# A change to a kernel

A Trainium2 kernel in raw Bass. Each change is traced through the code before it is run; then its result is given, and at the end why.

## The inputs

The reference program's inputs, by name, type and shape:

~~~text
x: float32 [8, 100, 1024]
ctx_4096: float32 [8, 361, 1024]
mask_1x1xSxS2_ff0: float32 [1, 1, 100, 361]
g_xattn: float32 [2]
g_ffn: float32 [2]
L0_xattn_Wq: float32 [1536, 1024]
L0_xattn_Wk: float32 [384, 1024]
L0_xattn_Wv: float32 [384, 1024]
L0_xattn_Wo: float32 [1024, 1536]
L0_ffn_W: float32 [1024, 1024]
L0_ffn_b: float32 [1024]
L0_ffn_Wq: float32 [256, 1024]
L0_ffn_Wk: float32 [256, 1024]
L0_ffn_A: float32 [8, 16, 1024]
L0_ffn_Bm: float32 [8, 1024, 16]
L1_xattn_Wq: float32 [4096, 1024]
L1_xattn_Wk: float32 [1024, 1024]
L1_xattn_Wv: float32 [1024, 1024]
L1_xattn_Wo: float32 [1024, 4096]
L1_xattn_q_norm_w: float32 [128]
L1_xattn_k_norm_w: float32 [128]
L1_ffn_W_res: float32 [16, 1024]
L1_ffn_W_pre: float32 [4, 1024]
L1_ffn_W_post: float32 [4, 1024]
L1_ffn_H_res_base: float32 [4, 4]
L1_ffn_H_pre_base: float32 [4]
L1_ffn_H_post_base: float32 [4]
L1_ffn_gate: float32 [1]
L1_ffn_W_branch: float32 [256, 256]
~~~

## The kernel

This version passes the check below. Parts that the changes do not touch are left out, as marked.

~~~python
from contextlib import ExitStack
import concourse.bass as bass
from concourse import mybir
F32 = mybir.dt.float32
F32R = mybir.dt.float32r
ALU = mybir.AluOpType
ACT = mybir.ActivationFunctionType
AX = mybir.AxisListType
P = 128
B, S, D = 8, 100, 1024
T = B * S
HT = T // 2
NC = D // P
# ... lines 14 to 25 left out
def allocators(nc, stack, stage):
    def sb(name, shape, dtype=F32):
        return stack.enter_context(nc.sbuf_tensor(f"{stage}_{name}", shape, dtype))
# ... lines 29 to 31 left out
    def sem(name):
        sems.append(nc.alloc_semaphore(f"{stage}_{name}"))
        return sems[-1]
# ... lines 35 to 42 left out
def project_context_layer1(nc, io, scratch):
# ... lines 44 to 47 left out
    RAW, OUTS, CTX = 4, 4, 3
    HEAD = 2
    ROW_BANKS = 6
    NW = 2 * NC
    with ExitStack() as stack:
        sb, ps, sem = allocators(nc, stack, "context1")
# ... lines 54 to 83 left out
        consts = sem("consts")
# ... lines 85 to 87 left out
        squared = sem("squared")
        summed = sem("summed")
        rooted = sem("rooted")
# ... lines 91 to 301 left out
            def bank_free(m):
                if m >= ROW_BANKS:
                    pe.wait_ge(bank_read, m - ROW_BANKS + 1)
# ... lines 305 to 336 left out
def project_layer0(nc, io, scratch, tokens, ln_hi, ln_lo):
    RING = 6
# ... lines 339 to 342 left out
    PAIRS = NC // 2
    with ExitStack() as stack:
        sb, ps, sem = allocators(nc, stack, "context0")
# ... lines 346 to 355 left out
        square = sb("square", [P, 2, 2, HT])
        root = sb("root", [P, HT])
        rstd = sb("rstd", [P, HT])
        mean_w = sb("mean_w", [P, P])
# ... lines 360 to 369 left out
        consts = sem("consts")
        mean_done = sem("mean_done")
        centred_done = sem("centred_done")
        squared = sem("squared")
        pair_read = sem("pair_read")
        rooted = sem("rooted")
        rstd_done = sem("rstd_done")
        normed = sem("normed")
        ln_hi_done = sem("ln_hi_done")
        ln_lo_done = sem("ln_lo_done")
# ... lines 380 to 392 left out
        def half(a, s, k):
            return a[:, 2 * k:2 * k + 2, s * HT:(s + 1) * HT]
# ... lines 395 to 478 left out
            def squares(s):
                for k in range(PAIRS):
                    act.wait_ge(centred_done, s * PAIRS + k + 1)
                    if k >= 2 or s:
                        act.wait_ge(pair_read, s * PAIRS + k - 1)
                    act.activation(square[:, k % 2], half(tokens, s, k), ACT.Square).then_inc(squared, 1)
            def roots(s):
                act.wait_ge(pair_read, (s + 1) * PAIRS)
                if s:
                    act.wait_ge(rstd_done, s)
                act.activation(root[:], ps_norm[:, s, :HT], ACT.Sqrt, bias=eps[:]).then_inc(rooted, 1)
            def round_normed(s):
                for k in range(PAIRS):
                    act.wait_ge(normed, s * PAIRS + k + 1)
                    act.activation(half(ln_hi, s, k), half(tokens, s, k), ACT.Copy).then_inc(ln_hi_done, 1)
# ... lines 494 to 527 left out
            def centre(s):
                dve.wait_ge(mean_done, s + 1)
                mean = ps_norm[:, s:s + 1, :HT].to_broadcast([P, 2, HT])
                for k in range(PAIRS):
                    dve.tensor_tensor(half(tokens, s, k), half(tokens, s, k), mean, ALU.subtract
                                      ).then_inc(centred_done, 1)
# ... lines 534 to 543 left out
            def remainder(s):
                for k in range(PAIRS):
                    dve.wait_ge(ln_hi_done, s * PAIRS + k + 1)
                    dve.tensor_tensor(half(ln_lo, s, k), half(tokens, s, k), half(ln_hi, s, k).bitcast(F32),
                                      ALU.subtract).then_inc(ln_lo_done, 1)
# ... lines 549 to 591 left out
            def bank_free(m):
                if m >= RING:
                    pe.wait_ge(bank_read, m - RING + 1)
            def mean(s):
                pe.wait_ge(x_load[s], 16)
                for c in range(NC):
                    mm = pe.matmul(ps_norm[:, s, :HT], mean_w[:], tokens[:, c, s * HT:(s + 1) * HT],
                                   start=(c == 0), stop=(c == NC - 1))
                mm.then_inc(mean_done, 1)
# ... lines 601 to 636 left out
def attend(nc, io, scratch, tokens, ln_hi, ln_lo, layer):
    G, HD = (G0, HD0) if layer == 0 else (G1, HD1)
    ROWS = [real_rows(kc) for kc in range(KC)] + ([S] if layer == 0 else [])
    NK, NCH = sum(ROWS), len(ROWS)
    NKE = NK + 1
# ... lines 642 to 644 left out
    SCALE = float(HD) ** -0.5
    HB = B // 2
    NU = 2 * G * HB
    QT = HG * HD // P
    REST = P - HD
    NQ = 2 * G * QT
    LEAD = 2 * QT
    Q_COPIES = O_COPIES = 1
    if layer == 0:
        Q_COPIES, O_COPIES = 2, 1 + QT
# ... lines 655 to 660 stand in the diff
        w_hi = sb("w_hi", [P, SPLIT, D], F32R)
        w_lo = sb("w_lo", [P, SPLIT, D], F32R)
# ... lines 663 to 676 left out
        exp_sum = sb("exp_sum", [S, P_SLOTS, HG])
# ... lines 678 to 685 stand in the diff
            square_hi = sb("square_hi", [HD, HT], F32R)
# ... lines 687 to 693 left out
        ps_gemm = ps("ps_gemm", [P, 2, BANK])
# ... lines 695 to 708 left out
        gemm_done = sem("gemm_done")
        q_read = sem("q_read")
        q_lo_done = sem("q_lo_done")
        o_read = sem("o_read")
# ... lines 713 to 727 left out
        q_sum_copied = sem("q_sum_copied")
# ... lines 729 to 734 stand in the diff
        block = stack.enter_context(nc.Block())
        def query_of(u):
            if layer == 1:
                n = u + LEAD - 1 if u else NQ
            elif u % HB == 0:
                return None
            else:
                n = QT * (u // HB + 2) + u % HB - 1
            return n if n < NQ else None
        tiles = [("q", n) for n in range(LEAD)]
        for u in range(NU):
            if u >= HB:
                tiles.append(("o", u - HB))
            if query_of(u) is not None:
# ... lines 749 to 755 stand in the diff
        def batch(u):
# ... lines 757 to 767 left out
        def output_tiles(u):
            if u == NU:
                return [place["o", v] for v in range(NU - HB, NU)]
            return [place["o", u - HB]] if HB <= u < NU else []
        def query_tiles(u):
# ... lines 773 to 782 stand in the diff
                kind, n = tiles[j]
# ... lines 784 to 833 left out
        def _(pool):
# ... lines 835 to 838 left out
            if layer == 1:
                pool.memset(eps[:], RMS_EPS * HD).then_inc(consts, 1)
                pool.memset(pick_raw[:], 0.0).then_inc(consts, 1)
                pool.wait_ge(consts, 4)
# ... lines 843 to 848 stand in the diff
                pool.wait_ge(consts, CONSTS - 1)
                pool.tensor_tensor(head_pick[:], pick_raw[:], one[:HD].unsqueeze(2).to_broadcast([HD, HG, HG]), ALU.mult
                                   ).then_inc(consts, 1)
            pool.wait_ge(consts, CONSTS)
            def weights(j):
                pool.wait_ge(w_load[j % RAW], (j // RAW + 1) * 16)
                if j >= SPLIT:
                    kind, n = tiles[j - SPLIT]
# ... lines 857 to 884 left out
            def squares(n):
# ... lines 886 to 890 left out
                pool.tensor_tensor(square_hi[:], q_square[:], one[:HD].to_broadcast([HD, HT]), ALU.mult
                                   ).then_inc(square_split, 1)
# ... lines 893 to 898 stand in the diff
                if j >= SPLIT - 1:
                    squares(j - SPLIT + 1)
                if j == LEAD - 3:
# ... lines 902 to 906 left out
            for u in range(NU):
# ... lines 908 to 910 left out
                split_keys(u + 3)
# ... lines 912 to 921 stand in the diff
            act.wait_ge(consts, CONSTS)
            def exps(u, pair):
                if u >= NU:
                    return
                slot = u % P_SLOTS
                act.wait_ge(maxed, 2 * u + pair + 1)
# ... lines 928 to 936 left out
            def normalise(u):
# ... lines 938 to 944 left out
            def copy_q(n):
# ... lines 946 to 956 left out
                if layer == 0:
                    act.activation(q_hi[:, i % 2, h], ps_gemm[:HD, bank, :HT], ACT.Copy, scale=SCALE).then_inc(q_read, 1)
                    act.activation(q_hi[h * REST:(h + 1) * REST, i % 2, HG - 1], ps_gemm[HD:P, bank, :HT], ACT.Copy,
                                   scale=SCALE).then_inc(q_read, 1)
# ... lines 961 to 967 left out
            def roots(i):
                act.wait_ge(r_turned, i + 1)
                if i >= 2:
                    act.wait_ge(r_ready, i - 1)
                act.activation(q_root[:, i % 2], ps_sum[:S, 0:HB * HG].rearrange("p (b h) -> p b h", h=HG), ACT.Sqrt,
                               bias=eps[:S]).then_inc(r_rooted, 1)
            def copy_turn(u, kc):
                act.wait_ge(turned, u * NCH + kc + 1)
# ... lines 976 to 981 stand in the diff
                    copy_sums(0)
                    roots(0)
                if n == LEAD - 3:
# ... lines 985 to 990 left out
            for u in range(NU):
# ... lines 992 to 1003 left out
                if i >= 2 and k == 0:
                    act.wait_ge(gemm_done, gemm_at["o", (i - 1) * HB - 1, 1] + 1)
                act.activation(o_hi[:HD, i % 2, :, k * S:(k + 1) * S],
                               ps_out[:HD, :QT * S].rearrange("p (h t) -> p h t", h=QT), ACT.Copy).then_inc(o_hi_done, 1)
                if layer == 0:
                    for t in range(QT):
                        act.activation(o_hi[HD:P, i % 2, t, k * S:(k + 1) * S],
                                       ps_out[t * REST:(t + 1) * REST, QT * S:HG * S], ACT.Copy).then_inc(o_hi_done, 1)
# ... lines 1012 to 1017 stand in the diff
            def split(j):
                if j < SPLIT:
                    dve.wait_ge(w_first_done, j + 1)
                else:
                    dve.wait_ge(w_hi_done, j - SPLIT + 1)
                dve.tensor_tensor(w_flat(w_lo, j % SPLIT, j), w_flat(w_raw, j % RAW, j),
                                  w_flat(w_hi, j % SPLIT, j).bitcast(F32), ALU.subtract).then_inc(w_lo_done, 1)
# ... lines 1025 to 1061 left out
            def invert(u):
                if u >= NU:
                    return
                slot = u % P_SLOTS
                dve.wait_ge(exped, (u + 1) * HG)
                dve.reciprocal(exp_inv[:, slot], exp_sum[:, slot]).then_inc(inverted, 1)
# ... lines 1068 to 1070 left out
            def remainder_turn(u, kc):
                dve.wait_ge(turn_hi_done, u * NCH + kc + 1)
                dve.tensor_tensor(pt_lo[:ROWS[kc], kc], ps_turn[:ROWS[kc], kc % 2, :HG * S], pt_hi[:ROWS[kc], kc].bitcast(F32),
                                  ALU.subtract).then_inc(turn_lo_done, 1)
            def accumulate(u, half):
                n = 2 * u + half
                m, at = 2 * (u % HB) + half, tokens_of(u)
                dve.wait_ge(gemm_done, gemm_at["o", u, half] + 1)
                if n >= NC:
# ... lines 1080 to 1085 stand in the diff
                remainder_q(j - SPLIT)
                split(j)
            remainder_q(LEAD - 3)
# ... lines 1089 to 1097 left out
            for u in range(NU):
# ... lines 1099 to 1119 left out
                if layer == 0:
                    for t in range(QT):
                        dve.tensor_tensor(o_lo[HD:P, i % 2, t, k * S:(k + 1) * S],
                                          ps_out[t * REST:(t + 1) * REST, QT * S:HG * S],
                                          o_hi[HD:P, i % 2, t, k * S:(k + 1) * S].bitcast(F32), ALU.subtract
                                          ).then_inc(o_lo_done, 1)
# ... lines 1126 to 1131 stand in the diff
                for half in range(2):
                    accumulate(u, half)
                if u == NU - HB:
                    split(place["o", NU - 1])
        @block.tensor
        def _(pe):
            pe.wait_ge(consts, CONSTS)
            def bank_free(n):
                if n >= 2:
# ... lines 1141 to 1148 stand in the diff
                        mm = pe.matmul(out, left[a](c), right[b](c), start=(c == 0 and a == b == 0),
                                       stop=(c == chunks - 1 and a == 1))
                mm.then_inc(gemm_done, 1)
            def queries(n):
                if n is None:
                    return
# ... lines 1155 to 1160 stand in the diff
                        (lambda c: ln_hi[:, c, tk], lambda c: ln_lo[:, c, tk]))
            def outputs(u, half):
                j, at, i = place["o", u], gemm_at["o", u, half], u // HB
# ... lines 1164 to 1166 left out
                bank_free(at)
                hi, lo = w_view(w_hi, j), w_view(w_lo, j)
# ... lines 1169 to 1174 stand in the diff
                i, h = n // HB, n % HB
# ... lines 1176 to 1234 left out
            for u in range(NU):
# ... lines 1236 to 1250 left out
                if u == NU - 1:
                    outputs(u - HB, 1)
# ... lines 1253 to 1258 stand in the diff
def middle(nc, io, tokens, ln_hi, ln_lo):
    E, DK, R = 8, 32, 16
    EC = E * DK // P
    EXPERTS = P // DK
    QK = 2 * EC
    TILES = QK + 1 + NC
    NJ = 2 * TILES
    RAW, SPLIT, EARLY = 3, 4, 3
    HB = B // 2
    PAIRS = NC // 2
    with ExitStack() as stack:
        sb, ps, sem = allocators(nc, stack, "middle")
# ... lines 1271 to 1273 left out
        bm_raw = sb("bm_raw", [P, D])
        bm_hi = sb("bm_hi", [P, D], F32R)
        bm_lo = sb("bm_lo", [P, D], F32R)
        centred = sb("centred", [P, 2, NC, HT])
        square = sb("square", [P, NC, HT])
        total4 = sb("total4", [P, PAIRS, HT])
# ... lines 1280 to 1295 left out
        mean_w = sb("mean_w", [P, P])
        eps = sb("eps", [P, 1])
        one = sb("one", [P, 1])
        gate_in = sb("gate_in", [P, 1])
        gate = sb("gate", [P, 1])
        bias = sb("bias", [P, NC])
        gated_bias = sb("gated_bias", [P, NC])
        ps_gemm = ps("ps_gemm", [P, BANKS, BANK])
        ps_mean = ps("ps_mean", [P, 2, BANK])
        ps_var = ps("ps_var", [P, BANK])
        ps_side = ps("ps_side", [P, BANK])
        w_load = [sem("w_load0"), sem("w_load1"), sem("w_load2")]
        side_load = sem("side_load")
        bm_load = sem("bm_load")
# ... lines 1310 to 1312 left out
        bm_hi_done = sem("bm_hi_done")
        bm_lo_done = sem("bm_lo_done")
        consts = sem("consts")
        gated = sem("gated")
# ... lines 1317 to 1323 left out
        o_read = sem("o_read")
# ... lines 1325 to 1331 left out
        summed = sem("summed")
        mean_done = sem("mean_done")
        centred_done = sem("centred_done")
        squared = sem("squared")
        squares_summed = sem("squares_summed")
        var_done = sem("var_done")
        rooted = sem("rooted")
        rstd_done = sem("rstd_done")
        normed = sem("normed")
        ln_hi_done = sem("ln_hi_done")
        ln_lo_done = sem("ln_lo_done")
# ... lines 1343 to 1357 stand in the diff
                if j >= RAW:
                    sp.wait_ge(w_lo_done, j - RAW + 1)
                sp.dma_start(w_raw[:, j % RAW], io["wf"][j % TILES].rearrange("p (c n) -> p c n", c=NC)
# ... lines 1361 to 1369 left out
        def _(pool):
# ... lines 1371 to 1378 left out
            for c in range(EC):
                for e in range(EXPERTS):
                    at = c * EXPERTS + e
# ... lines 1382 to 1384 left out
            def weights(j):
# ... lines 1386 to 1390 left out
                pool.tensor_tensor(w_hi[:, j % SPLIT], w_raw[:, j % RAW], one[:].unsqueeze(2).to_broadcast([P, NC, P]),
# ... lines 1392 to 1403 stand in the diff
            weights(EARLY + 3)
# ... lines 1405 to 1408 left out
        def _(act):
            act.wait_ge(consts, CONSTS)
            def squares(n, k):
                act.wait_ge(centred_done, n * PAIRS + k + 1)
                if n and k == 0:
                    act.wait_ge(var_done, n)
                act.activation(square[:, 2 * k:2 * k + 2], centred_pair(n, k), ACT.Square).then_inc(squared, 1)
            def roots(n):
                act.wait_ge(var_done, n + 1)
                if n:
                    act.wait_ge(rstd_done, n)
# ... lines 1420 to 1426 stand in the diff
                    act.wait_ge(k_read, EC * s)
                act.activation(q[:, c], ps_gemm[:, (TILES * s + c) % BANKS, :HT], ACT.Copy).then_inc(q_read, 1)
            def copy_h(s):
                act.wait_ge(main_done, TILES * s + QK + 1)
                act.activation(h[:], ps_gemm[:, (TILES * s + QK) % BANKS, :HT], ACT.Copy).then_inc(h_read, 1)
            def exps(s):
                act.wait_ge(softmax, SOFTMAX * s + 2)
                act.activation(weight[:], shifted[:], ACT.Exp, scale=float(DK) ** -0.5).then_inc(exped, 1)
            def round_wh(s):
                act.wait_ge(wh_done, s + 1)
                if s:
                    act.wait_ge(out_done, NC * s)
                act.activation(wh_hi[:], wh[:], ACT.Copy).then_inc(wh_hi_done, 1)
            for j in range(EARLY):
                act.wait_ge(w_load[j % RAW], 16)
# ... lines 1442 to 1482 stand in the diff
                if j >= NJ:
# ... lines 1484 to 1487 left out
                    dve.wait_ge(w_hi_done, j - EARLY + 1)
# ... lines 1489 to 1502 stand in the diff
                dve.tensor_tensor(square[:, 0:2], square[:, 0:2], square[:, 2:4], ALU.add).then_inc(squares_summed, 1)
                dve.wait_ge(squares_summed, done + 2)
# ... lines 1505 to 1512 stand in the diff
                dve.reciprocal(rstd[:], root[:]).then_inc(rstd_done, 1)
                dve.wait_ge(rstd_done, n + 1)
                dve.wait_ge(squared, (n + 1) * PAIRS)
            def normalise(n, k):
                dve.tensor_tensor(centred_pair(n, k), centred_pair(n, k), rstd[:].unsqueeze(1).to_broadcast([P, 2, HT]),
# ... lines 1518 to 1524 stand in the diff
                dve.wait_ge(q_read, EC * s + c + 1)
                dve.wait_ge(main_done, j + 1)
                dve.tensor_tensor(qk[:, c], ps_gemm[:, j % BANKS, :HT], q[:, c], ALU.mult).then_inc(k_read, 1)
            def maxima(s):
                score = ps_side[:S, 0:HB * E].rearrange("p (b e) -> p b e", e=E)
                dve.wait_ge(scored, s + 1)
                dve.tensor_reduce(neg_max[:], score, AX.X, ALU.max, negate=True).then_inc(softmax, 1)
                dve.wait_ge(softmax, SOFTMAX * s + 1)
                dve.tensor_tensor(shifted[:], score, neg_max[:].unsqueeze(2).to_broadcast([S, HB, E]), ALU.add
                                  ).then_inc(softmax, 1)
            def gating(s):
# ... lines 1536 to 1546 left out
            def weigh(s):
                dve.wait_ge(weight_turned, s + 1)
                dve.wait_ge(h_read, s + 1)
                dve.tensor_tensor(wh[:], ps_side[:, :HT], h[:], ALU.mult).then_inc(wh_done, 1)
                dve.wait_ge(wh_hi_done, s + 1)
                dve.tensor_tensor(wh_lo[:], wh[:], wh_hi[:].bitcast(F32), ALU.subtract).then_inc(wh_lo_done, 1)
            def accumulate(s, m):
                if m == 0:
                    dve.wait_ge(biased, (s + 1) * PAIRS)
                dve.wait_ge(out_done, NC * s + m + 1)
                bank = (TILES * s + QK + 1 + m) % BANKS
                dve.scalar_tensor_tensor(tokens[:, m, half(s)], ps_gemm[:, bank, :HT], gate[:], tokens[:, m, half(s)],
# ... lines 1559 to 1645 stand in the diff
                j = TILES * s + t
                bank = ps_gemm[:, j % BANKS, :HT]
                pe.wait_ge(w_lo_done, j + 1)
                if j >= BANKS:
# ... lines 1650 to 1656 left out
                    else:
# ... lines 1658 to 1665 stand in the diff
                mm.then_inc(main_done, 1)
            def extra(s, m):
                bank = ps_gemm[:, (TILES * s + QK + 1 + m) % BANKS, :HT]
                if m == 0:
                    pe.wait_ge(wh_lo_done, s + 1)
                    pe.wait_ge(bm_lo_done, 1)
                col = slice(m * P, (m + 1) * P)
                for w, x in ((bm_hi, wh_hi), (bm_hi, wh_lo), (bm_lo, wh_hi)):
                    mm = pe.matmul(bank, w[:, col], x[:], start=False, stop=(w is bm_lo))
                mm.then_inc(out_done, 1)
            def score(s):
                pe.wait_ge(k_read, EC * (s + 1))
                for b in range(HB):
                    for c in range(EC):
                        mm = pe.matmul(ps_side[:S, b * E:(b + 1) * E], qk[:, c, b * S:(b + 1) * S], pick[:, c],
                                       start=(c == 0), stop=(c == EC - 1))
                mm.then_inc(scored, 1)
            def turn(s):
                pe.wait_ge(softmax, SOFTMAX * (s + 1))
                for b in range(HB):
# ... lines 1686 to 1739 stand in the diff
    NL = N * N + 2 * N
    TAU, ITERS, EPS_LN, EPS_RMS = 0.1, 50, 1e-5, 1.1920929e-07
    BV = 4
    RING = 8
    QUARTER = NC // 2
    PRE_DIAGS = B * N
    with ExitStack() as stack:
        sb, ps, sem = allocators(nc, stack, "mix")
# ... lines 1748 to 1750 left out
        mean_w = sb("mean_w", [P, P])
# ... lines 1752 to 1764 left out
        scale = sb("scale", [S, B])
# ... lines 1766 to 1784 left out
        ps_mean = ps("ps_mean", [P, BANK])
# ... lines 1786 to 1788 left out
        consts = sem("consts")
# ... lines 1790 to 1796 left out
        rooted = sem("rooted")
# ... lines 1798 to 1800 left out
        gated = sem("gated")
# ... lines 1802 to 2027 left out
            def normalise(turn):
                view = turned(h[:]) if turn else h[:]
                step(dve.tensor_reduce(side[:], view, AX.X, ALU.add))
                step(dve.reciprocal(side2[:], side[:]))
                step(dve.tensor_tensor(h[:], h[:], (columns if turn else rows)(side2[:]), ALU.mult))
# ... lines 2033 to 2070 left out
def gated_blocks(nc, io, out):
    scratch = {
        name: nc.dram_tensor(f"scratch_{name}", shape, F32, kind="Internal").ap()
# ... lines 2074 to 2079 left out
        sb, _, _ = allocators(nc, stack, "stream")
        tokens = sb("tokens", [P, NC, T])
# ... lines 2082 to 2132 left out
    }
def kernel(**inputs):
# ... lines 2135 to 2141 stand in the diff
        arrays[f"in_{name}"] = value
        io[name] = nc.dram_tensor(f"in_{name}", value.shape, F32, kind="ExternalInput").ap()
# ... lines 2144 to 2147 left out
~~~

## The check

Each version is built for the chip and then run in the instruction-level simulator with its race detector on. The run must end, and the outputs must be finite and agree with the reference within bounds. A version can fail by a data race, a semaphore race, a deadlock, NaN or inf, wrong values, a read of memory that it has not written, or a refusal by the build. The simulator fills memory that was never written with NaN and refuses most reads of bytes that still belong to an earlier tile. The race detector takes semaphore waits and drains, with what follows from them, as order. Queue order serves between TensorE's matmuls and transposes, except in the row-tile case below; on another engine it does not order a compute instruction's write after an earlier compute instruction's read, whatever the distance. It also counts as data races, when nothing orders them, two engines on one PSUM bank and 32-partition quadrant, reads included; two matmuls from different row tiles of one tiling mode into one bank and quadrant; and two Pool instructions in which different Q7 cores both read or both write the same 16 partitions, the cores being counted from each operand's start partition. A wait on an engine's compute instruction covers its earlier compute instructions. Most reads of SBUF or PSUM bytes last written under another tensor's name are refused, padding included.

## Change 1, to the kernel above

~~~diff
--- before.py
+++ after.py
@@ -655,6 +655,15 @@
     RAW, SPLIT = 2, 3
     P_SLOTS, K_SLOTS, V_SLOTS = 3, 2, 2
     V_DMAS = 2
+    PAIRS = NC // 2
+    if layer == 0:
+        NORM_HALF, C_SLOTS = 0, 4
+        ADD_AT, MEAN_AT, CENTRE_AT, SQUARE_AT, GATHER_AT, FOLD_AT = (20, 20, 21, 21), 22, (23, 23, 24, 24), (24, 24, 25, 25), (25, 26, 26), 26
+        VAR_AT, INVERT_AT, SCALE_AT, HIGH_AT, LOW_AT = 27, 28, (28, 29, 29, 30), (29, 30, 30, 31), (30, 31, 31, 31)
+    else:
+        NORM_HALF, C_SLOTS = 1, 3
+        ADD_AT, MEAN_AT, CENTRE_AT, SQUARE_AT, GATHER_AT, FOLD_AT = (1, 2, 3, 4), 5, (6, 7, 8, 9), (7, 8, 9, 10), (9, 10, 11), 12
+        VAR_AT, INVERT_AT, SCALE_AT, HIGH_AT, LOW_AT = 13, 14, (15, 16, 17, 18), (16, 17, 18, 19), (17, 18, 19, 20)
     with ExitStack() as stack:
         sb, ps, sem = allocators(nc, stack, f"attend{layer}")
         w_raw = sb("w_raw", [P, RAW, D])
@@ -678,8 +687,13 @@
         exp_inv = sb("exp_inv", [S, P_SLOTS, HG])
         ident = sb("ident", [P, P])
         one = sb("one", [P, 1])
-        gate_in = sb("gate_in", [P, 1])
         gate = sb("gate", [P, 1])
+        norm_sum = sb("norm_sum", [P, 2, HT])
+        norm_mean = sb("norm_mean", [P, HT])
+        norm_rstd = sb("norm_rstd", [P, HT])
+        centred = sb("centred", [P, C_SLOTS, 2, HT])
+        mean_w = sb("mean_w", [P, P])
+        norm_eps = sb("norm_eps", [P, 1])
         if layer == 1:
             mask = sb("mask", [S, KEYS])
             q_square = sb("q_square", [HD, HT])
@@ -729,6 +743,15 @@
         r_turned = sem("r_turned")
         r_rooted = sem("r_rooted")
         r_ready = sem("r_ready")
+        norm_added = sem("norm_added")
+        mean_copied = sem("mean_copied")
+        centred_done = sem("centred_done")
+        norm_squared = sem("norm_squared")
+        norm_rooted = sem("norm_rooted")
+        norm_inverted = sem("norm_inverted")
+        norm_scaled = sem("norm_scaled")
+        ln_hi_done = sem("ln_hi_done")
+        ln_lo_done = sem("ln_lo_done")
         consts = sem("consts")
         side_load = sem("side_load")
         gated = sem("gated")
@@ -749,7 +772,16 @@
                 tiles.append(("q", query_of(u)))
         tiles += [("o", u) for u in range(NU - HB, NU)]
         place = {tile: j for j, tile in enumerate(tiles)}
-        gemms = [(kind, n, half) for kind, n in tiles for half in range(2 if kind == "o" else 1)]
+        gemms = [("q", n, 0) for n in range(LEAD)]
+        for u in range(NU + 1):
+            for v in (range(NU - HB, NU) if u == NU else range(max(u - HB, 0), max(u - HB + 1, 0))):
+                gemms += [("o", v, 0), ("o", v, 1)]
+            if u < NU and query_of(u) is not None:
+                gemms.append(("q", query_of(u), 0))
+            if u == MEAN_AT:
+                gemms.append(("mean", 0, 0))
+            if u == VAR_AT:
+                gemms.append(("var", 0, 0))
         gemm_at = {gemm: j for j, gemm in enumerate(gemms)}
         def where(u):
             return u // (G * HB), u // HB % G, u % HB
@@ -773,10 +805,12 @@
             return [place["q", query_of(u)]] if u < NU and query_of(u) is not None else []
         def step_tiles(u):
             return output_tiles(u) + query_tiles(u)
-        CONSTS = 12 if layer == 1 else 5
+        CONSTS = 14 if layer == 1 else 7
+        def norm_pair(a, k):
+            return a[:, 2 * k:2 * k + 2, NORM_HALF * HT:(NORM_HALF + 1) * HT]
         @block.sync
         def _(sp):
-            sp.dma_start(gate_in[:], io["gx"][layer]).then_inc(side_load, 16)
+            sp.dma_start(gate[:], io["gx"][layer]).then_inc(side_load, 16)
             if layer == 1:
                 sp.dma_start(mask[:], io["mask"]).then_inc(side_load, 16)
             def tile(j):
@@ -843,6 +877,8 @@
                 for h in range(HG):
                     pool.memset(pick_raw[:, h, h:h + 1], 1.0).then_inc(consts, 1)
             pool.memset(one[:], 1.0).then_inc(consts, 1)
+            pool.memset(mean_w[:], 1.0 / D).then_inc(consts, 1)
+            pool.memset(norm_eps[:], 1e-5).then_inc(consts, 1)
             pool.memset(k_raw[:, :, NK:NKE], 0.0).then_inc(consts, 1)
             pool.memset(v_in[:, :, NCH - 1], 0.0).then_inc(consts, 1)
             if layer == 1:
@@ -893,6 +929,25 @@
                 pool.wait_ge(square_split, 2 * n + 1)
                 pool.tensor_tensor(square_lo[:], q_square[:], square_hi[:].bitcast(F32), ALU.subtract
                                    ).then_inc(square_split, 1)
+            def add_tokens(k):
+                if k == 0:
+                    if layer == 0:
+                        pool.wait_ge(o_read, NU)
+                    pool.tensor_tensor(norm_sum[:], norm_pair(tokens, 0), norm_pair(tokens, 1), ALU.add).then_inc(norm_added, 1)
+                    return
+                pool.wait_ge(norm_added, k)
+                if k < PAIRS - 1:
+                    pool.tensor_tensor(norm_sum[:], norm_sum[:], norm_pair(tokens, k + 1), ALU.add).then_inc(norm_added, 1)
+                else:
+                    pool.tensor_tensor(norm_sum[:, 0], norm_sum[:, 0], norm_sum[:, 1], ALU.add).then_inc(norm_added, 1)
+            def add_squares(k):
+                pool.wait_ge(norm_squared, k + 1)
+                if k > 1:
+                    pool.wait_ge(norm_added, PAIRS + k - 1)
+                pool.tensor_tensor(norm_sum[:], norm_sum[:], centred[:, k % C_SLOTS], ALU.add).then_inc(norm_added, 1)
+            def fold_squares():
+                pool.wait_ge(norm_added, 2 * PAIRS - 1)
+                pool.tensor_tensor(norm_sum[:, 0], norm_sum[:, 0], norm_sum[:, 1], ALU.add).then_inc(norm_added, 1)
             for j in range(LEAD):
                 if j >= SPLIT:
                     weights(j)
@@ -912,10 +967,17 @@
                 for j in output_tiles(u + 1)[1:] + query_tiles(u + 1):
                     weights(j)
                 squares(query_of(u))
+                for k in range(PAIRS):
+                    if u == ADD_AT[k]:
+                        add_tokens(k)
+                    if k and u == GATHER_AT[k - 1]:
+                        add_squares(k)
+                if u == FOLD_AT:
+                    fold_squares()
         @block.scalar
         def _(act):
             act.wait_ge(side_load, 16 * (1 + layer))
-            act.activation(gate[:], gate_in[:], ACT.Tanh).then_inc(gated, 1)
+            act.activation(gate[:], gate[:], ACT.Tanh).then_inc(gated, 1)
             for j in range(SPLIT):
                 act.wait_ge(w_load[j % RAW], (j // RAW + 1) * 16)
                 act.activation(w_flat(w_hi, j, j), w_flat(w_raw, j % RAW, j), ACT.Copy).then_inc(w_first_done, 1)
@@ -976,6 +1038,21 @@
                 if u:
                     act.wait_ge(pv_done, u)
                 act.activation(pt_hi[:ROWS[kc], kc], ps_turn[:ROWS[kc], kc % 2, :HG * S], ACT.Copy).then_inc(turn_hi_done, 1)
+            def copy_mean():
+                at = gemm_at["mean", 0, 0]
+                act.wait_ge(gemm_done, at + 1)
+                act.activation(norm_mean[:], ps_gemm[:, at % 2, :HT], ACT.Copy).then_inc(mean_copied, 1)
+            def square_centred(k):
+                act.wait_ge(centred_done, k + 1)
+                out = norm_sum[:] if k == 0 else centred[:, k % C_SLOTS]
+                act.activation(out, centred[:, k % C_SLOTS], ACT.Square).then_inc(norm_squared, 1)
+            def root_variance():
+                at = gemm_at["var", 0, 0]
+                act.wait_ge(gemm_done, at + 1)
+                act.activation(norm_rstd[:], ps_gemm[:, at % 2, :HT], ACT.Sqrt, bias=norm_eps[:]).then_inc(norm_rooted, 1)
+            def round_normed(k):
+                act.wait_ge(norm_scaled, k + 1)
+                act.activation(norm_pair(ln_hi, k), centred[:, k % C_SLOTS], ACT.Copy).then_inc(ln_hi_done, 1)
             for n in range(LEAD):
                 copy_q(n)
                 if layer == 1 and n == HG:
@@ -1012,6 +1089,15 @@
                 if layer == 1 and k == 1 and u + HB < NU:
                     roots(i + 1)
                 copy_q(query_of(u))
+                if u == MEAN_AT:
+                    copy_mean()
+                for m in range(PAIRS):
+                    if u == SQUARE_AT[m]:
+                        square_centred(m)
+                    if u == HIGH_AT[m]:
+                        round_normed(m)
+                if u == VAR_AT:
+                    root_variance()
         @block.vector
         def _(dve):
             dve.wait_ge(gated, 1)
@@ -1080,6 +1166,27 @@
                     dve.wait_ge(o_read, n - NC + 1)
                 dve.scalar_tensor_tensor(tokens[:, m, at], ps_gemm[:, gemm_at["o", u, half] % 2, :HT], gate[:],
                                          tokens[:, m, at], ALU.mult, ALU.add).then_inc(o_read, 1)
+            def centre(n):
+                k = n % PAIRS
+                if n == 0:
+                    dve.wait_ge(mean_copied, 1)
+                if n == C_SLOTS:
+                    dve.wait_ge(norm_squared, 1)
+                dve.tensor_tensor(centred[:, k % C_SLOTS], norm_pair(tokens, k),
+                                  norm_mean[:].unsqueeze(1).to_broadcast([P, 2, HT]), ALU.subtract).then_inc(centred_done, 1)
+            def invert_root():
+                dve.wait_ge(norm_rooted, 1)
+                dve.reciprocal(norm_rstd[:], norm_rstd[:]).then_inc(norm_inverted, 1)
+                dve.wait_ge(norm_inverted, 1)
+            def scale(k):
+                centre(PAIRS + k)
+                dve.wait_ge(centred_done, PAIRS + k + 1)
+                dve.tensor_tensor(centred[:, k % C_SLOTS], centred[:, k % C_SLOTS],
+                                  norm_rstd[:].unsqueeze(1).to_broadcast([P, 2, HT]), ALU.mult).then_inc(norm_scaled, 1)
+            def remainder_normed(k):
+                dve.wait_ge(ln_hi_done, k + 1)
+                dve.tensor_tensor(norm_pair(ln_lo, k), centred[:, k % C_SLOTS], norm_pair(ln_hi, k).bitcast(F32),
+                                  ALU.subtract).then_inc(ln_lo_done, 1)
             for j in range(SPLIT):
                 split(j)
             for j in range(SPLIT, LEAD):
@@ -1126,6 +1233,16 @@
                 if layer == 1 and k == 1 and u + HB < NU:
                     scales(i + 1)
                 remainder_q(query_of(u))
+                for m in range(PAIRS):
+                    if u == CENTRE_AT[m]:
+                        centre(m)
+                if u == INVERT_AT:
+                    invert_root()
+                for m in range(PAIRS):
+                    if u == LOW_AT[m]:
+                        remainder_normed(m)
+                    if u == SCALE_AT[m]:
+                        scale(m)
             accumulate(NU - 1 - HB, 1)
             split(place["o", NU - 2])
             for u in range(NU - HB, NU):
@@ -1141,8 +1258,10 @@
                     kind, at, half = gemms[n - 2]
                     if kind == "q":
                         pe.wait_ge(q_lo_done, (at + 1) * Q_COPIES)
+                    elif kind == "o":
+                        pe.wait_ge(o_read, 2 * at + half + 1)
                     else:
-                        pe.wait_ge(o_read, 2 * at + half + 1)
+                        pe.wait_ge(mean_copied if kind == "mean" else norm_rooted, 1)
             def product(out, chunks, left, right):
                 for c in range(chunks):
                     for a, b in ((0, 0), (0, 1), (1, 0)):
@@ -1155,6 +1274,8 @@
                 j, at, s = place["q", n], gemm_at["q", n, 0], n // (G * QT)
                 tk = slice(s * HT, (s + 1) * HT)
                 pe.wait_ge(w_lo_done, j + 1)
+                if layer == 1 and n == G * QT:
+                    pe.wait_ge(ln_lo_done, PAIRS)
                 bank_free(at)
                 hi, lo = w_view(w_hi, j), w_view(w_lo, j)
                 product(ps_gemm[:, at % 2, :HT], NC, (lambda c: hi[:, c], lambda c: lo[:, c]),
@@ -1169,6 +1290,11 @@
                 col = slice(half * P, (half + 1) * P)
                 product(ps_gemm[:, at % 2, :HT], QT, (lambda h: hi[:, h, col], lambda h: lo[:, h, col]),
                         (lambda h: o_hi[:, i % 2, h], lambda h: o_lo[:, i % 2, h]))
+            def norm_gemm(kind):
+                at = gemm_at[kind, 0, 0]
+                pe.wait_ge(norm_added, PAIRS if kind == "mean" else 2 * PAIRS)
+                bank_free(at)
+                pe.matmul(ps_gemm[:, at % 2, :HT], mean_w[:], norm_sum[:, 0], start=True, stop=True).then_inc(gemm_done, 1)
             def sum_squares(n):
                 if n >= NU:
                     return
@@ -1253,6 +1379,10 @@
                 if layer == 1 and k == 1 and u + HB < NU:
                     turn_sums(i + 1)
                 queries(query_of(u))
+                if u == MEAN_AT:
+                    norm_gemm("mean")
+                if u == VAR_AT:
+                    norm_gemm("var")
             for u in range(NU - HB, NU):
                 for half in range(2):
                     outputs(u, half)
@@ -1343,15 +1473,14 @@
         block = stack.enter_context(nc.Block())
         CONSTS = 6 + EC * EXPERTS
         SOFTMAX = 6
-        DIRECT = (0, 3)
         def half(s):
             return slice(s * HT, (s + 1) * HT)
         def pair(a, s, k):
             return a[:, 2 * k:2 * k + 2, half(s)]
+        def normed_pair(a, n, k):
+            return pair(a, 1 - n, k)
         def centred_pair(n, k):
-            return centred[:, n % 2, 2 * k:2 * k + 2]
-        def added_before(n):
-            return 3 * len([m for m in range(n) if m not in DIRECT])
+            return centred[:, n, 2 * k:2 * k + 2]
         @block.sync
         def _(sp):
             def tile(j):
@@ -1392,12 +1521,12 @@
                                    ALU.mult).then_inc(w_hi_done, 1)
             def add_bias(s):
                 pool.wait_ge(bias_gated, 1)
-                pool.wait_ge(centred_done, (s + 1) * PAIRS)
+                if s == 1:
+                    pool.wait_ge(centred_done, PAIRS)
                 for k in range(PAIRS):
                     pool.tensor_tensor(pair(tokens, s, k), pair(tokens, s, k),
                                        gated_bias[:, 2 * k:2 * k + 2].unsqueeze(2).to_broadcast([P, 2, HT]), ALU.add
                                        ).then_inc(biased, 1)
-            pool.wait_ge(ln_lo_done, PAIRS)
             for j in range(EARLY, EARLY + 3):
                 weights(j)
             add_bias(0)
@@ -1420,7 +1549,7 @@
                 act.activation(root[:], ps_var[:, :HT], ACT.Sqrt, bias=eps[:]).then_inc(rooted, 1)
             def round_normed(n, k):
                 act.wait_ge(normed, n * PAIRS + k + 1)
-                act.activation(pair(ln_hi, n % 2, k), centred_pair(n, k), ACT.Copy).then_inc(ln_hi_done, 1)
+                act.activation(normed_pair(ln_hi, n, k), centred_pair(n, k), ACT.Copy).then_inc(ln_hi_done, 1)
             def copy_q(s, c):
                 act.wait_ge(main_done, TILES * s + c + 1)
                 if s:
@@ -1442,41 +1571,28 @@
                 act.activation(w_hi[:, j], w_raw[:, j], ACT.Copy).then_inc(w_first_done, 1)
             act.wait_ge(side_load, 32)
             act.activation(gate[:], gate_in[:], ACT.Tanh).then_inc(gated, 1)
+            act.wait_ge(bm_load, 16)
+            act.activation(bm_hi[:], bm_raw[:], ACT.Copy).then_inc(bm_hi_done, 1)
+            copy_q(0, 0)
+            copy_q(0, 1)
             for k in range(PAIRS):
                 squares(0, k)
+            copy_h(0)
+            exps(0)
+            round_wh(0)
             roots(0)
             for k in range(PAIRS):
                 round_normed(0, k)
-            act.wait_ge(bm_load, 16)
-            act.activation(bm_hi[:], bm_raw[:], ACT.Copy).then_inc(bm_hi_done, 1)
+            copy_q(1, 0)
+            copy_q(1, 1)
             for k in range(PAIRS):
                 squares(1, k)
-                if k == 1:
-                    copy_q(0, 0)
-            copy_q(0, 1)
+            copy_h(1)
+            exps(1)
+            round_wh(1)
             roots(1)
-            copy_h(0)
-            exps(0)
-            round_wh(0)
             for k in range(PAIRS):
                 round_normed(1, k)
-            copy_q(1, 0)
-            copy_q(1, 1)
-            squares(2, 0)
-            squares(2, 1)
-            copy_h(1)
-            squares(2, 2)
-            squares(2, 3)
-            exps(1)
-            round_wh(1)
-            roots(2)
-            for k in range(PAIRS):
-                round_normed(2, k)
-            for k in range(PAIRS):
-                squares(3, k)
-            roots(3)
-            for k in range(PAIRS):
-                round_normed(3, k)
         @block.vector
         def _(dve):
             def split(j):
@@ -1489,14 +1605,14 @@
                 dve.tensor_tensor(w_lo[:, j % SPLIT], w_raw[:, j % RAW], w_hi[:, j % SPLIT].bitcast(F32),
                                   ALU.subtract).then_inc(w_lo_done, 1)
             def sum_tokens(n):
-                at, done = half(n % 2), added_before(n)
+                at, done = half(1 - n), 3 * n
                 dve.tensor_tensor(total4[:], tokens[:, 0:4, at], tokens[:, 4:8, at], ALU.add).then_inc(summed, 1)
                 dve.wait_ge(summed, done + 1)
                 dve.tensor_tensor(total4[:, 0:2], total4[:, 0:2], total4[:, 2:4], ALU.add).then_inc(summed, 1)
                 dve.wait_ge(summed, done + 2)
                 dve.tensor_tensor(total4[:, 0], total4[:, 0], total4[:, 1], ALU.add).then_inc(summed, 1)
             def sum_squares(n):
-                done = added_before(n)
+                done = 3 * n
                 dve.wait_ge(squared, (n + 1) * PAIRS)
                 dve.tensor_tensor(square[:, 0:4], square[:, 0:4], square[:, 4:8], ALU.add).then_inc(squares_summed, 1)
                 dve.wait_ge(squares_summed, done + 1)
@@ -1505,8 +1621,8 @@
                 dve.tensor_tensor(square[:, 0], square[:, 0], square[:, 1], ALU.add).then_inc(squares_summed, 1)
             def centre(n, k):
                 dve.wait_ge(mean_done, n + 1)
-                dve.tensor_tensor(centred_pair(n, k), pair(tokens, n % 2, k),
-                                  ps_mean[:, n % 2:n % 2 + 1, :HT].to_broadcast([P, 2, HT]), ALU.subtract
+                dve.tensor_tensor(centred_pair(n, k), normed_pair(tokens, n, k),
+                                  ps_mean[:, n:n + 1, :HT].to_broadcast([P, 2, HT]), ALU.subtract
                                   ).then_inc(centred_done, 1)
             def invert(n):
                 dve.wait_ge(rooted, n + 1)
@@ -1518,7 +1634,7 @@
                                   ALU.mult).then_inc(normed, 1)
             def remainder(n, k):
                 dve.wait_ge(ln_hi_done, n * PAIRS + k + 1)
-                dve.tensor_tensor(pair(ln_lo, n % 2, k), centred_pair(n, k), pair(ln_hi, n % 2, k).bitcast(F32),
+                dve.tensor_tensor(normed_pair(ln_lo, n, k), centred_pair(n, k), normed_pair(ln_hi, n, k).bitcast(F32),
                                   ALU.subtract).then_inc(ln_lo_done, 1)
             def multiply_k(s, c):
                 j = TILES * s + EC + c
@@ -1559,87 +1675,78 @@
                                          ALU.mult, ALU.add).then_inc(o_read, 1)
             split(0)
             split(1)
-            sum_tokens(1)
             dve.wait_ge(gated, 1)
             dve.tensor_scalar(gated_bias[:], bias[:], gate[:], None, ALU.mult).then_inc(bias_gated, 1)
-            for k in range(PAIRS):
-                centre(0, k)
+            split(2)
+            sum_tokens(0)
+            split(3)
+            split(4)
+            centre(0, 0)
+            centre(0, 1)
+            multiply_k(0, 0)
+            centre(0, 2)
+            centre(0, 3)
+            split(5)
+            multiply_k(0, 1)
+            dve.wait_ge(bm_hi_done, 1)
+            dve.tensor_tensor(bm_lo[:], bm_raw[:], bm_hi[:].bitcast(F32), ALU.subtract).then_inc(bm_lo_done, 1)
+            split(6)
+            maxima(0)
+            gating(0)
+            split(7)
+            weigh(0)
+            sum_squares(0)
+            split(8)
+            accumulate(0, 0)
+            split(9)
+            accumulate(0, 1)
+            invert(0)
+            split(10)
+            accumulate(0, 2)
+            normalise(0, 0)
+            normalise(0, 1)
+            split(11)
+            accumulate(0, 3)
+            normalise(0, 2)
+            normalise(0, 3)
+            split(12)
+            for m in range(4, NC):
+                accumulate(0, m)
+                remainder(0, m - 4)
+                split(9 + m)
+            dve.wait_ge(o_read, NC)
+            sum_tokens(1)
+            multiply_k(1, 0)
+            split(17)
             centre(1, 0)
             centre(1, 1)
-            invert(0)
-            for k in range(PAIRS):
-                normalise(0, k)
-            for k in range(PAIRS):
-                remainder(0, k)
-            split(2)
+            multiply_k(1, 1)
+            split(18)
             centre(1, 2)
             centre(1, 3)
-            split(3)
-            dve.wait_ge(bm_hi_done, 1)
-            dve.tensor_tensor(bm_lo[:], bm_raw[:], bm_hi[:].bitcast(F32), ALU.subtract).then_inc(bm_lo_done, 1)
-            split(4)
+            split(19)
+            maxima(1)
+            gating(1)
+            split(20)
+            weigh(1)
             sum_squares(1)
-            multiply_k(0, 0)
-            split(5)
-            multiply_k(0, 1)
+            split(21)
+            accumulate(1, 0)
+            split(22)
+            accumulate(1, 1)
             invert(1)
-            split(6)
-            maxima(0)
-            split(7)
-            gating(0)
-            weigh(0)
+            split(23)
+            accumulate(1, 2)
             normalise(1, 0)
             normalise(1, 1)
-            split(8)
+            split(24)
+            accumulate(1, 3)
             normalise(1, 2)
             normalise(1, 3)
-            for m in range(NC):
-                accumulate(0, m)
-                split(9 + m)
-                if m < 2:
-                    remainder(1, 2 * m)
-                    remainder(1, 2 * m + 1)
-            dve.wait_ge(o_read, NC)
-            sum_tokens(2)
-            multiply_k(1, 0)
-            split(17)
-            centre(2, 0)
-            centre(2, 1)
-            multiply_k(1, 1)
-            split(18)
-            centre(2, 2)
-            centre(2, 3)
-            split(19)
-            maxima(1)
-            split(20)
-            gating(1)
-            weigh(1)
-            sum_squares(2)
-            split(21)
-            for m in range(NC):
+            split(25)
+            for m in range(4, NC):
                 accumulate(1, m)
-                split(22 + m)
-                if m == 0:
-                    invert(2)
-                    normalise(2, 0)
-                if m == 1:
-                    normalise(2, 1)
-                    normalise(2, 2)
-                if m == 2:
-                    normalise(2, 3)
-                    remainder(2, 0)
-                if m == 3:
-                    remainder(2, 1)
-                    remainder(2, 2)
-                if m == 4:
-                    remainder(2, 3)
-            for k in range(PAIRS):
-                centre(3, k)
-            invert(3)
-            for k in range(PAIRS):
-                normalise(3, k)
-            for k in range(PAIRS):
-                remainder(3, k)
+                remainder(1, m - 4)
         @block.tensor
         def _(pe):
             def product(s, t):
@@ -1658,8 +1765,8 @@
                         pe.wait_ge(o_read, NC * r + u - QK)
                 hi, lo = w_hi[:, j % SPLIT], w_lo[:, j % SPLIT]
                 for c in range(NC):
-                    if t == 0 and c % 2 == 0:
-                        pe.wait_ge(ln_lo_done, PAIRS * s + c // 2 + 1)
+                    if s == 1 and t == 0 and c % 2 == 0:
+                        pe.wait_ge(ln_lo_done, c // 2 + 1)
                     for w, x in ((hi, ln_hi), (hi, ln_lo), (lo, ln_hi)):
                         mm = pe.matmul(bank, w[:, c], x[:, c, half(s)], start=(c == 0 and w is hi and x is ln_hi),
                                        stop=(c == NC - 1 and w is lo and t <= QK))
@@ -1686,54 +1793,34 @@
                     mm = pe.transpose(ps_side[:, b * S:(b + 1) * S], spread[:, b].rearrange("p e r -> p (e r)"),
                                       ident[:S, :S])
                 mm.then_inc(weight_turned, 1)
-            def mean_part(n, c):
-                mm = pe.matmul(ps_mean[:, n % 2, :HT], mean_w[:], tokens[:, c, half(n % 2)], start=(c == 0),
-                               stop=(c == NC - 1))
-                if c == NC - 1:
-                    mm.then_inc(mean_done, 1)
             def mean(n):
-                pe.wait_ge(summed, added_before(n) + 3)
-                pe.matmul(ps_mean[:, n % 2, :HT], mean_w[:], total4[:, 0], start=True, stop=True).then_inc(mean_done, 1)
-            def variance_parts(n):
+                pe.wait_ge(summed, 3 * (n + 1))
+                pe.matmul(ps_mean[:, n, :HT], mean_w[:], total4[:, 0], start=True, stop=True).then_inc(mean_done, 1)
+            def variance(n):
                 if n:
                     pe.wait_ge(rooted, n)
-                for c in range(NC):
-                    if c % 2 == 0:
-                        pe.wait_ge(squared, n * PAIRS + c // 2 + 1)
-                    mm = pe.matmul(ps_var[:, :HT], mean_w[:], square[:, c], start=(c == 0), stop=(c == NC - 1))
-                mm.then_inc(var_done, 1)
-            def variance(n):
-                pe.wait_ge(rooted, n)
-                pe.wait_ge(squares_summed, added_before(n) + 3)
+                pe.wait_ge(squares_summed, 3 * (n + 1))
                 pe.matmul(ps_var[:, :HT], mean_w[:], square[:, 0], start=True, stop=True).then_inc(var_done, 1)
             pe.wait_ge(consts, CONSTS)
-            for c in range(NC):
-                mean_part(0, c)
-            mean(1)
-            variance_parts(0)
             for s in range(2):
                 for t in range(TILES):
                     product(s, t)
                     if s == 1 and t == 0:
                         extra(0, NC - 1)
-                    if s == 1 and t == 2:
-                        mean(2)
-                    if t == (3 if s == 0 else 7):
-                        variance(s + 1)
+                    if t == 1 + s:
+                        mean(s)
                     if t == QK:
                         score(s)
-                    if t == QK + 1:
+                    if t == QK + 2:
                         turn(s)
-                    if t > QK + 1:
+                    if t == QK + 3:
+                        extra(s, 0)
+                        extra(s, 1)
+                    if t > QK + 3:
                         extra(s, t - QK - 2)
-                    if s == 1 and t >= QK + 4:
-                        pe.wait_ge(o_read, NC + t - QK - 3)
-                        mean_part(3, t - QK - 4)
+                    if t == QK + 4:
+                        variance(s)
             extra(1, NC - 1)
-            for c in range(TILES - QK - 4, NC):
-                pe.wait_ge(o_read, NC + c + 1)
-                mean_part(3, c)
-            variance_parts(3)
 def mix_streams(nc, io, tokens, out):
     N, C = 4, D // 4
     CC = C // P
@@ -2135,7 +2222,7 @@
     import numpy as np
     import concourse.bacc as bacc
     from concourse.bass_utils import run_bass_kernel_spmd
-    nc = bacc.Bacc("TRN2", target_bir_lowering=False, num_devices=1)
+    nc = bacc.Bacc("TRN2", target_bir_lowering=False, num_devices=1, dynamic_dma_scratch_size=1024)
     arrays, io = {}, {}
     for name, value in lay_out({k: np.asarray(v) for k, v in inputs.items()}).items():
         value = np.ascontiguousarray(value)
~~~

### Trace

1. The diff, hunk by hunk.
- attend constants: PAIRS, C_SLOTS and the `*_AT` step tables.
- Buffers: `gate_in` goes; `norm_sum`, `norm_mean`, `norm_rstd`, `centred`, `mean_w`, `norm_eps` come.
- Nine new semaphores.
- `gemms` is rebuilt with "mean" and "var" entries, which shifts the `ps_gemm` bank parity.
- CONSTS +2, `norm_pair`, and the gate DMA straight into `gate`.
- Pool: two memsets, `add_tokens`, `add_squares`, `fold_squares`.
- ACT: in-place Tanh, `copy_mean`, `square_centred`, `root_variance`, `round_normed`.
- DVE: `centre`, `invert_root`, `scale`, `remainder_normed`.
- PE: `bank_free` kinds, `norm_gemm`, an `ln_lo_done` wait in `queries`.
- middle: n now normalises half 1-n; norms 2 and 3 go; ACT, DVE and PE orders are rewritten; `product` waits on `ln_lo_done` only for s=1, t=0; extras move.
- Bacc gets `dynamic_dma_scratch_size=1024`.

2. Constants. Layer 1: the passing CONSTS of 12 gains two memsets, giving 14; `pool.wait_ge(consts, CONSTS - 1)` asks 13, everything before `head_pick`. Layer 0: 5+2=7. ACT and PE wait for CONSTS before `norm_eps` and `mean_w` are read. This closes.

3. Is `gate` written before it is read? The DMA fills it, ACT waits `side_load`, Tanh works in place, and DVE waits `gated`. Closed.

4. `norm_sum` counts. `add_tokens` 0..3 bring `norm_added` to 4 and PE asks PAIRS=4. `square_centred(0)` overwrites `norm_sum` on ACT; ACT has already waited for the mean gemm in `copy_mean`, so PE's read is over. `add_squares` 1, 2, 3 make 5, 6, 7, with waits of 5 and 6 before the second and third; the fold waits 7 and makes 8=2*PAIRS, which the "var" gemm asks. Closed.

5. Does layer 1's three-slot `centred` overwrite a slot still being read? k=3 uses slot 0. `centre(3)` waits `norm_squared` 1, so ACT's read of slot 0 is over. `scale(3)` at step 18 rewrites slot 0, read by `remainder_normed(0)` on DVE at step 17. DVE queue order alone does not order that write after the read. But in step 17 m=0 comes before m=2, and `scale(2)` issues `centre(6)` and waits `centred_done` 7, which covers the earlier remainder. ACT's read of slot 0 is covered by `dve.wait_ge(ln_hi_done, k + 1)`. Closed.

6. Gemm banks in layer 0. At u=22 the list has (o,18,0), (o,18,1), a query, then mean. Mean takes the bank of (o,18,1) and waits `o_read` 38. The position of that accumulate in DVE's step 22 is in left-out lines. The later gemm that follows mean by two waits `mean_copied`. Nothing printed contradicts this. G1 is also left out, so the printed lines cannot place layer 1's `queries(G * QT)` against LOW_AT's last step, 20.

7. Space: the attend buffers grow by about 19 KiB in layer 0 and 16 KiB in layer 1, while the scratch setting falls to 1024. The total cannot be formed, because many allocations are left out.

8. middle, constants: EC=8*32/128=2, QK=4, TILES=4+1+8=13, NJ=26. For s=0 the products are j=0..12; product(1,0) is j=13.
Early part: DVE does splits 0, 1, 2, `sum_tokens(0)`, splits 3, 4. PE issues products 0 and 1, then mean(0) with `summed` 3. `centre(0,0)` gets `mean_done` 1. `multiply_k(0, 0)` needs `q_read` 1 and `main_done` 3, both reachable: ACT's `copy_q(0, 0)` precedes its squares. `add_bias(1)` waits `centred_done` 4, so half 1 has been centred before it is changed; half 0 has no earlier reader in this stage that needs a wait. Closes.

9. middle, centre of s=0. The PE order per t is:
- t=6: `turn(0)`.
- t=7: extra(0,0), extra(0,1), so `out_done` is 2.
- t=8: extra(0,2), variance(0).
- t=9..12: `extra(s, t - QK - 2)` gives m=3, 4, 5, 6, so `out_done` is 7 after t=12.
DVE gives `gating(0)` before split(7), then `weigh(0)`, `sum_squares(0)`, split(8). PE at t=7 needs `w_lo_done` 8; at t=8 it needs 9. ACT's `roots(0)` follows `round_wh(0)`, and variance(0) needs `squares_summed` 3. `invert(0)` is after accumulate(0,1), which needs `out_done` 2. All are reachable.
Then accumulate(0,2) needs 3 (t=8) and accumulate(0,3) needs 4 (t=9, with split(9) done and bank reader `o_read` 1).

10. The tail of s=0 on DVE:
`for m in range(4, NC): accumulate(0, m); remainder(0, m - 4); split(9 + m)`.
- m=4: needs `out_done` 5 from t=10; split(10) is done. remainder(0,0) makes `ln_lo_done` 1; split(13) follows.
- m=5: `out_done` 6 from t=11; `ln_lo_done` 2; split(14).
- m=6: `out_done` 7 from t=12, split(12) done; `ln_lo_done` 3; split(15).
- m=7: accumulate(0,7) waits `dve.wait_ge(out_done, NC * s + m + 1)`, which is 8.
Who makes the eighth? Within s=0 the last extra is m=6. extra(0,7) is issued only by `if s == 1 and t == 0: extra(0, NC - 1)`, after `product(s, t)` has been issued whole.

11. Can product(1,0) be issued whole? `w_lo_done` 14 is there from split(13). Inside it: `if s == 1 and t == 0 and c % 2 == 0: pe.wait_ge(ln_lo_done, c // 2 + 1)`. At c=0, 2, 4 it asks 1, 2, 3, all reached. At c=6 it asks 4. The fourth increment is remainder(0,3), placed on DVE after accumulate(0,7) in the same m=7 trip. DVE sits in accumulate(0,7) for `out_done` 8; PE sits at c=6 for `ln_lo_done` 4.

12. Could another increment break the cycle? `ln_lo_done` is incremented in middle's `remainder` on DVE, and the printed DVE calls before m=7 are remainders 0, 1, 2. `out_done` is incremented by `extra` alone, and its calls are all printed. PE issues in program order, so extra(0,7) cannot pass the wait at c=6. The old version had remainders 1,0..1,3 done by m=1, so this cycle is new. It follows to a failure on every schedule.

13. Remaining places. s=1: the tail accumulate(1,7) needs extra(1,7), issued after the t loop with no `ln_lo_done` wait, so that half has no such cycle. Writes of ln half 0 by `round_normed(1, k)` follow var_done 2, after all s=0 products on PE. `ps_var` reuse waits `rooted`. Splits 0..25 are all present.

14. Weighing: the attend part shows no race in the printed lines, with unseen placement and space as residual risk. The cycle in middle is certain: accumulate(0,7) → extra(0,7) → product(1,0) at c=6 → remainder(0,3) → accumulate(0,7). The forecast is a deadlock between DVE and PE in middle.

Verdict before the run: it deadlocks (chance of passing: 3 in 100).

### Result

The version deadlocked.

~~~text
DeadlockException: Deadlock detected!
simulate(): machine quiescent with 30 timeline(s) still parked — deadlock:
  core 0 I-12372: parked on SemWait { wait: SyncWait { sync_type: semaphore, id: 107, ant_name: Some("middle_w_lo_done"), wait_mode: sem_ge_imm, wait_value: Some(17), wait_reg: None }, receive_overhead_ns: 0 }
  core 0 I-12467: parked on SemWait { wait: SyncWait { sync_type: semaphore, id: 114, ant_name: Some("middle_main_done"), wait_mode: sem_ge_imm, wait_value: Some(14), wait_reg: None }, receive_overhead_ns: 35 }
  core 0 I-12534: parked on SemWait { wait: SyncWait { sync_type: semaphore, id: 114, ant_name: Some("middle_main_done"), wait_mode: sem_ge_imm, wait_value: Some(14), wait_reg: None }, receive_overhead_ns: 4 }
  core 0 I-12676: parked on SemWait { wait: SyncWait { sync_type: semaphore, id: 115, ant_name: Some("middle_out_done"), wait_mode: sem_ge_imm, wait_value: Some(8), wait_reg: None }, receive_overhead_ns: 7 }
[cut]
~~~

## Trying a fix

Steps 10 to 12 found it. I-12676, parked on middle_out_done 8, is accumulate(0, 7). The two waits for middle_main_done 14 need the unfinished product(1, 0); middle_w_lo_done 17 needs split(16), queued behind accumulate(0, 7). The message is cut before any middle_ln_lo_done wait.

~~~diff
--- before.py
+++ after.py
@@ -1712,6 +1712,6 @@
             split(12)
             for m in range(4, NC):
+                remainder(0, m - 4)
                 accumulate(0, m)
-                remainder(0, m - 4)
                 split(9 + m)
             dve.wait_ge(o_read, NC)
~~~

remainder(0, 3) now precedes accumulate(0, 7) and needs only ln_hi_done 4, which follows normalise(0, 3). So ln_lo_done reaches 4, product(1, 0) ends and extra(0, 7) makes out_done 8. No count or buffer changes, and half 1 of ln_lo has no reader in middle before product(1, 0). The s=1 tail has no such cycle. The risk is a second fault in the later attend stage, whose group count and total space are not printed. Chance of passing: 77 in 100.

The patched version passed the check.

The run confirms that the swap breaks the cycle and that the check finds no second fault behind it; the patched version was not run on a chip. The patch cures the fault and keeps the whole change. `accumulate(0, m)` for m = 4 to 7 now also stands behind the wait for `ln_hi_done` m - 3. The s = 1 tail needs no mending. That the attend stage comes later is a guess at left-out lines.

## Why change 1 failed

The deciding rule is that each queue issues in program order, so a wait also holds back every signal behind it. The PSUM page of the Trainium skill calls VectorE's queue strict FIFO and has TensorE's matmuls start and complete in program order; the order of the calls comes from the code. The kernel before the change had finished its `remainder(1, ...)` calls at m = 1, ahead of `accumulate(0, 7)`. The debugging page of the Trainium skill lists unsatisfiable waits as a cause of hangs, so a chip would hang too (not run).

The trace in hindsight. The forecast of a deadlock was right. Steps 10 and 11 decided it, and both hold; step 12 rightly names the earlier placement of the remainders as the old protection.

Step 6 rested on left-out lines: "a query, then mean" assumes that `query_of(22)` is not None, which depends on the unprinted `G0` and on `QT`, whose value is not printed either. Step 9's "bank reader `o_read` 1" assumes the unprinted `BANKS`. Step 7 left the space total open.

The patched version passed with the attend part unchanged, which settles the space, bank and placement doubts for the simulator's check. It says nothing about the chip.

To carry over. When a change moves a signal behind a wait on the same queue, in a loop or not, check that the wait does not need, directly or through other waits, an instruction that another queue issues only after receiving that signal. In a loop, count the last trip too.
